# A change to a kernel

A Trainium2 kernel in Tile. Each change is traced through the code before it is run; then its result is given, and at the end why.

## The kernel

This version passes the check below. Parts that the changes do not touch are left out, as marked.

~~~python
from contextlib import ExitStack
import concourse.bass as bass
import concourse.tile as tile
from concourse import mybir
from concourse.masks import make_causal_mask, make_identity
from concourse._compat import with_exitstack
F32 = mybir.dt.float32
FR = mybir.dt.float32r
BF = mybir.dt.bfloat16
U32 = mybir.dt.uint32
I32 = mybir.dt.int32
AF = mybir.ActivationFunctionType
ALU = mybir.AluOpType
AX = mybir.AxisListType
P = 128
B, T, D = 4, 2048, 256
H, HD = 16, 16
NG = 4
BT = 512
HB = BT // 2
NQ = T // BT
NB = B * NQ
E, I = 16, 192
EW = 2 * 2 * I + 2 * D
N = B * T
TT = 512
REG = N + TT
NT = (4 * N + E * (TT - 1)) // TT
ROW = D + 4 + 4 + 8
VG = 4 * (HD + 1) + 16
SCALE = HD**-0.5
EPS = 1e-5
NEG = -1e30
class Budget:
    def __init__(self):
        self.bank, self.vector, self.pool = 1, 0.0, 0.0
    def step(self, vector, pool):
        self.bank = 1
        self.vector = min(self.vector + vector, 2.0)
        self.pool = min(self.pool + pool, 2.5)
    def has(self, need):
        bank, vector, pool = need
        return bank <= self.bank and (not vector or self.vector > 0) and (not pool or self.pool > 0)
    def take(self, need):
        bank, vector, pool = need
        self.bank -= bank
        self.vector -= vector
        self.pool -= pool
class Background:
    def __init__(self, budget):
        self.queue = []
        self.budget = budget
        self.need = (0, 0, 0)
        self.pulled = 0
    def add(self, gen):
        self.queue.append(gen)
        if len(self.queue) == 1:
            self.ready()
    def ready(self):
        if self.queue:
            self.need = next(self.queue[0])
    def pull(self, n=1):
        while n > 0 and self.queue:
            self.budget.take(self.need)
            n -= 1
            self.pulled += 1
            try:
                self.need = next(self.queue[0])
            except StopIteration:
                self.queue.pop(0)
                self.ready()
    def fill(self, n=99):
        while n > 0 and self.queue and self.budget.has(self.need):
            self.pull(1)
            n -= 1
    def drain(self):
        while self.queue:
            self.pull(1)
@with_exitstack
def adaln_attention_moe(
    ctx: ExitStack,
    tc: tile.TileContext,
    x: bass.AP,
    qkv_w: bass.AP,
    qkv_b: bass.AP,
    out_w: bass.AP,
    out_b: bass.AP,
    gate_w: bass.AP,
    gate_bias: bass.AP,
    w_all: bass.AP,
    c: bass.AP,
    wmod: bass.AP,
    rope: bass.AP,
    before: bass.AP,
    small: bass.AP,
    out: bass.AP,
):
    nc = tc.nc
    PSUM = bass.MemoryType.PSUM
    EN = mybir.EngineType
    const = ctx.enter_context(tc.tile_pool(name="const", bufs=1))
    dram = ctx.enter_context(tc.tile_pool(name="dram", bufs=1, space=bass.MemoryType.DRAM))
    ident = const.tile([P, P], F32, name="ident")
    make_identity(nc, ident)
    mhalf = const.tile([P, 4], F32, name="mhalf")
    nc.vector.memset(mhalf, -0.5)
    cT = const.tile([P, 2, B], F32, name="cT")
    nc.sync.dma_start(cT, c)
    gwT = const.tile([P, 2, E], F32, name="gwT")
    nc.sync.dma_start(gwT, gate_w)
    gbias = const.tile([P, E], F32, name="gbias")
    nc.sync.dma_start(gbias, gate_bias.partition_broadcast(P))
    bef = const.tile([P, E, E], F32, name="bef")
    nc.sync.dma_start(bef, before.partition_broadcast(P))
    sml = const.tile([P, 3, E], F32, name="sml")
    nc.sync.dma_start(sml, small.partition_broadcast(P))
    befb = const.tile([P, E, E], BF, name="befb")
    nc.vector.tensor_copy(befb, bef)
    iota, first, steps = (sml[:, k, :] for k in range(3))
    iota_p = const.tile([P, 1], F32, name="iota_p")
    nc.gpsimd.iota(iota_p, [[0, 1]], base=0, channel_multiplier=1, allow_small_or_imprecise_dtypes=True)
    earlier = const.tile([P, P], BF, name="earlier")
    nc.gpsimd.memset(earlier, 1.0)
    nc.gpsimd.affine_select(
        out=earlier, in_=earlier, compare_op=ALU.is_gt, fill=0.0, base=0,
        pattern=[[1, P]], channel_multiplier=-1,
    )
    ones = const.tile([P, P], BF, name="ones")
    nc.vector.memset(ones, 1.0)
    xs = dram.tile([E * REG, ROW], F32, name="xs")
    yd = dram.tile([4 * N + NT * TT, D], F32, name="yd")
    aside = const.tile([P, TT // P], F32, name="aside")
    nc.gpsimd.iota(
        aside, [[1, TT // P]], base=4 * N, channel_multiplier=TT // P,
        allow_small_or_imprecise_dtypes=True,
    )
    four = const.tile([P, 4], F32, name="four")
    nc.gpsimd.iota(
        four, [[4 * P, 4]], base=-1, channel_multiplier=4, allow_small_or_imprecise_dtypes=True
    )
    with tc.tile_pool(name="zero", bufs=1) as zp:
        zeros = zp.tile([P, TT // P, ROW], F32, name="zeros")
        nc.vector.memset(zeros, 0.0)
        nc.vector.memset(zeros[:, :, D : D + 4], -1.0)
        for e in range(E):
            nc.scalar.dma_start(
                xs[e * REG : e * REG + TT, :].rearrange("(p t) d -> p (t d)", p=P),
                zeros.rearrange("p t d -> p (t d)"),
            )
    mod = const.tile([P, 4, B], F32, name="mod")
    def gate(pool, g, name):
        sign = pool.tile(list(g.shape), F32, name=f"sign{name}")
        nc.vector.tensor_scalar(sign, g, 0.0, 2.0, ALU.is_ge, ALU.mult)
        nc.vector.tensor_scalar_add(sign, sign, -1.0)
        mag = pool.tile(list(g.shape), F32, name=f"mag{name}")
        nc.vector.tensor_scalar_mul(mag, g, -1.0)
        nc.vector.tensor_max(mag, mag, g)
        nc.vector.tensor_scalar_max(mag, mag, 0.25)
        nc.vector.tensor_mul(g, sign, mag)
    with tc.tile_pool(name="modw", bufs=1) as mw, tc.tile_pool(
        name="modp", bufs=1, space=PSUM
    ) as mp:
        wm = mw.tile([P, 2, 6 * D], F32, name="wm")
        nc.sync.dma_start(wm, wmod.rearrange("(k p) n -> p k n", p=P))
        sg = mw.tile([P, 2, B], F32, name="sg")
        nc.scalar.activation(sg, cT, AF.Sigmoid)
        nc.vector.tensor_mul(sg, sg, cT)
        pm = mp.tile([P, 4, B], F32, name="pm")
        for m in range(4):
            for k in range(2):
                nc.tensor.matmul(
                    pm[:, m, :],
                    lhsT=wm[:, k, m * P : (m + 1) * P],
# ... lines 174 to 179 left out
        rows = mw.tile([B, 4, D], F32, name="rows")
        for m in range(4):
            pr = mp.tile([B, D], F32, name=f"pr{m}")
            for k in range(2):
                nc.tensor.matmul(
                    pr,
                    lhsT=sg[:, k, :],
# ... lines 187 to 189 left out
                )
            nc.vector.tensor_copy(rows[:, m, :], pr)
        nc.vector.tensor_scalar_add(rows[:, 2, :], rows[:, 2, :], 1.0)
        gate(mw, rows[:, 0, :], "a")
        gate(mw, rows[:, 3, :], "b")
        rowd = dram.tile([B, 4 * D], F32, name="rowd")
        nc.sync.dma_start(rowd, rows.rearrange("b m d -> b (m d)"))
    x1d = [dram.tile([P, 4 * D], F32, name=f"x1d{n}") for n in range(NB)]
    hTd = [dram.tile([P, 2 * BT], F32, name=f"hTd{n}") for n in range(NB)]
    rowx = const.tile([P, NB, 4, 4], U32, name="rowx")
    run = const.tile([P, E], F32, name="run")
    nc.vector.tensor_copy(run, first)
    between = const.tile([1, 1], F32, name="between")
    def normalise(xb, pools, xn):
        mv = pools.tile([P, 4, 2], F32, tag="mv", name="mv")
        for t in range(4):
            yield 0, 0.6, 0
            st = pools.tile([P, 6], F32, tag="bst", name="bst")
# ... lines 208 to 210 left out
        rs = pools.tile([P, 4], F32, tag="rs", name="rs")
# ... lines 212 to 221 left out
    def transposed(rows, to, pools, psum, tag, evict):
        hT = pools.tile([P, 2, BT], F32, tag=to, name=to, bufs=1)
        for k in range(2):
            if k:
                yield 1, 0, 0
            pt = psum.tile([P, BT], F32, tag=tag, name="pt")
            for t in range(4):
                nc.tensor.transpose(
                    pt[:, t * P : (t + 1) * P], rows[:, t, k * P : (k + 1) * P], ident
                )
            evict(hT[:, k, :], pt, k)
        return hT
    def route(lg, tp):
        sc = tp.tile([P, 4, E], F32, tag="sc", name="sc")
# ... lines 236 to 239 left out
        sb = tp.tile([P, 4, E], F32, tag="sb", name="sb")
# ... lines 241 to 243 left out
        prs = tp.tile([P, 16, 6], F32, tag="prs", name="prs", bufs=1)
# ... lines 245 to 247 left out
        gs = tp.tile([P, 4, 4], F32, tag="gs", name="gs")
        nc.vector.tensor_reduce(gs.rearrange("p t g -> p (t g)"), prs, AX.X, ALU.max)
        yield 0, 0.8, 0
        def ranks(v, k, allowed):
# ... lines 252 to 255 left out
            gt = tp.tile(full, BF, tag=f"gt{k}", name=f"gt{k}", bufs=1)
# ... lines 257 to 259 left out
            eq = tp.tile(full, BF, tag=f"eq{k}", name=f"eq{k}", bufs=1)
# ... lines 261 to 272 left out
            rk = tp.tile([P, 4, k], F32, tag=f"rk{k}", name=f"rk{k}")
# ... lines 274 to 276 left out
        am = tp.tile([P, 4, E], BF, tag="am", name="am")
# ... lines 278 to 287 left out
        ch = tp.tile([P, 4, E], F32, tag="ch", name="ch")
        nc.vector.scalar_tensor_tensor(ch, re, 4.0, am, ALU.is_lt, ALU.mult)
        w = tp.tile([P, 4, E], F32, tag="w", name="w")
        nc.vector.tensor_mul(w, ch, sc)
        den = tp.tile([P, 4], F32, tag="den", name="den")
# ... lines 293 to 300 left out
    def send(n, xp, tp, psum, tag):
        yield 0, 0, 0
        row = xp.tile([P, 4, ROW], F32, tag="xs", name="row")
        xb = row[:, :, :D]
        nc.sync.dma_start(xb, x1d[n].rearrange("p (t d) -> p t d", d=D))
        if modbs[1] != n // NQ:
            modbs[1] = n // NQ
            modb = tp.tile([P, 2, D], F32, tag="modb", name="modb", bufs=1)
# ... lines 309 to 322 left out
        yield 1, 0, 0
        def evict(to, pt, k):
            nc.scalar.copy(to, pt)
        hT = yield from transposed(h, "hT2", tp, psum, tag, evict)
# ... lines 327 to 329 left out
        lg = psum.tile([P, 4, E], F32, tag=tag, name="lg")
# ... lines 331 to 341 left out
        chb = tp.tile([P, 4, E], BF, tag="chb", name="chb")
# ... lines 343 to 345 left out
        pk = psum.tile([P, 5, E], F32, tag=tag, name="pk")
        flat = chb.rearrange("p t e -> p (t e)")
        to = pk.rearrange("p t e -> p (t e)")
# ... lines 349 to 361 left out
        pos = tp.tile([P, 4, E], F32, tag="pos", name="pos")
# ... lines 363 to 365 left out
        full = [P, 4, 4, E]
        sel = tp.tile(full, F32, tag="sel", name="sel", bufs=1)
# ... lines 368 to 375 left out
        for of, to in (
            (pos.unsqueeze(2).to_broadcast(full), None),
            (w.unsqueeze(2).to_broadcast(full), row[:, :, D + 4 : D + 8]),
            (iotas, row[:, :, D : D + 4]),
        ):
            yield 0, 1.0, 0
            each = tp.tile(full, F32, tag="each", name="each", bufs=1)
            nc.vector.tensor_mul(each, sel, of)
            if to is None:
                got = tp.tile([P, 4, 4], F32, tag="got", name="got", bufs=1)
# ... lines 386 to 405 left out
    qd = [dram.tile([2 * NG * P, BT], F32, name=f"qd{n}") for n in range(NB)]
    kd = [dram.tile([2 * NG * P, BT], F32, name=f"kd{n}") for n in range(NB)]
    vd = [dram.tile([P, NG, 4, VG], F32, name=f"vd{n}") for n in range(NB)]
    with ExitStack() as actx:
        acst = actx.enter_context(tc.tile_pool(name="acst", bufs=1))
        kvp = actx.enter_context(tc.tile_pool(name="kv", bufs=3))
        xp = actx.enter_context(tc.tile_pool(name="xa", bufs=1))
        tp = actx.enter_context(tc.tile_pool(name="ta", bufs=2))
        ep = actx.enter_context(tc.tile_pool(name="ea", bufs=4))
        psp = actx.enter_context(tc.tile_pool(name="ps", bufs=3, space=PSUM))
        pop = actx.enter_context(tc.tile_pool(name="po", bufs=1, space=PSUM))
        wps = actx.enter_context(tc.tile_pool(name="wps", bufs=1, space=PSUM))
        actx.enter_context(tc.manual_schedule(engines={EN.PE, EN.Activation, EN.DVE, EN.Pool}))
        idb = acst.tile([P, P], BF, name="idb")
        nc.vector.tensor_copy(idb, ident)
        mask = acst.tile([P, 4, P], BF, name="mask")
# ... lines 422 to 424 left out
        pick = acst.tile([P, P], FR, name="pick")
# ... lines 426 to 428 left out
        wqkv = acst.tile([P, 2, 3 * D], F32, name="wqkv")
        nc.sync.dma_start(wqkv, qkv_w.rearrange("(k p) n -> p k n", p=P))
        bqkv = acst.tile([P, 3 * D], F32, name="bqkv")
        nc.sync.dma_start(bqkv, qkv_b.partition_broadcast(P))
        wo = acst.tile([P, 2, D], F32, name="wo")
        nc.sync.dma_start(wo, out_w)
        ob = acst.tile([P, D], F32, name="ob")
        nc.sync.dma_start(ob, out_b.partition_broadcast(P))
        rp = acst.tile([P, T // P, 2, 2, HD // 2], F32, name="rp")
        nc.sync.dma_start(rp, rope)
        mparts, mbs = [], []
        for n in range(2):
            t_ = acst.tile([P, 4, 4, 2 + NQ], F32, name=f"mparts{n}")
            nc.gpsimd.memset(t_, NEG)
            mparts.append(t_)
            t_ = acst.tile([P, 4, P], FR, name=f"mb{n}")
            nc.gpsimd.memset(t_.bitcast(F32), 0.0)
            mbs.append(t_)
        va_new = acst.tile([P, NG, 4, VG], F32, name="va")
# ... lines 448 to 451 left out
        def prologue(n):
            b, qb = divmod(n, NQ)
            yield 0, 0, 0
            xb = xp.tile([P, 4, D], F32, tag="xp", name="xb")
# ... lines 456 to 459 left out
            yield 1, 0, 0
            def evict(to, pt, k):
                nc.scalar.activation(
                    to,
                    pt,
                    AF.Identity,
                    bias=mod[:, k, b : b + 1],
                    scale=mod[:, 2 + k, b : b + 1],
                )
            hT = yield from transposed(xn, "hT", tp, wps, "w", evict)
            rest = None
            def lower(cols, whole, high, low):
                nc.gpsimd.tensor_tensor(
                    low[:, :, cols], whole, high[:, :, cols].bitcast(F32), ALU.subtract
                )
            def store(half, high, low):
                for c_ in range(4):
                    to = (qd, kd)[c_ // 2][n].rearrange("(h part d) t -> part h d t", part=4, d=HD)
                    to = to[:, 8 * (c_ % 2) : 8 * (c_ % 2) + 8]
                    for part in range(4):
                        of = (high, low, *((high, low) if c_ < 2 else (low, high)))[part]
                        nc.sync.dma_start(
                            to[part][:, :, half * HB : (half + 1) * HB], of[:, c_, :].bitcast(F32)
                        )
            for t in range(4):
                lT = [hT[:, k, t * P : (t + 1) * P] for k in range(2)]
                yield 1, 0.7, 0
                pq = wps.tile([P, BT], F32, tag="w", name="pq")
# ... lines 488 to 491 left out
                qk = tp.tile([P, 2 * D], F32, tag="qk", name="qk", bufs=1)
# ... lines 493 to 499 left out
                pv = wps.tile([P, D], F32, tag="w", name="pv")
# ... lines 501 to 512 left out
                for s in range(2):
                    yield 0, 0, 1.3
                    r_ = tp.tile(full, F32, tag=f"r{s}", name=f"r{s}", bufs=1)
# ... lines 516 to 527 left out
                pt = wps.tile([P, 4, P], F32, tag="w", name="ptq")
# ... lines 529 to 534 left out
                if t % 2 == 0:
                    high = tp.tile([P, 4, HB], FR, tag="high", name="high", bufs=1)
                    low = tp.tile([P, 4, HB], FR, tag="low", name="low", bufs=1)
                cols = slice(t % 2 * P, (t % 2 + 1) * P)
                nc.scalar.copy(high[:, :, cols], pt)
                whole = tp.tile([P, 4, P], F32, tag="whole", name="whole", bufs=1)
# ... lines 541 to 549 left out
        for n in range(NQ, NB, NQ):
            for pair in ((1, 2), (0, 3)):
                units += [[(n + k, g) for k in pair] for g in range(NG)]
        def pairs(rows, g):
            return rows[2 * g * P : (2 * g + 2) * P, :].rearrange("(q p) t -> p q t", p=P)
        def load(u):
            qt = kvp.tile([P, 2, 2, BT], FR, tag="qt", name="qt")
            for k, (n, g) in enumerate(units[u]):
                nc.sync.dma_start(qt[:, k].bitcast(F32), pairs(qd[n], g))
                qts[n, g] = qt[:, k]
            b, qb = divmod(n, NQ)
            kt = kvp.tile([P, 2, T], FR, tag="kt", name="kt")
            va = kvp.tile([P, T // P, VG], F32, tag="vg", name="vg")
            for kb in range(qb + 1):
                m = b * NQ + kb
                nc.sync.dma_start(
                    kt[:, :, kb * BT : (kb + 1) * BT].bitcast(F32), pairs(kd[m], g)
                )
                nc.sync.dma_start(va[:, 4 * kb : 4 * kb + 4, :], vd[m][:, g])
            for n, g in units[u]:
                kts[n, g], vas[n, g] = kt, va
        mts, turns = {}, []
        def row_max(n, g):
# ... lines 573 to 577 left out
            for q in range(2):
                def scores(ps, t, key, width, to, start=True, stop=True):
                    for half in range(2):
                        rows = slice(64 * half, 64 * half + 64)
                        nc.tensor.matmul(
                            ps[:, half, to : to + width],
                            lhsT=qt[rows, q, t * P : (t + 1) * P],
                            rhs=kt[rows, q, key : key + width],
                            start=start,
                            stop=stop,
                            skip_group_check=True,
                        )
                def best(ps, to, width):
                    nc.vector.tensor_reduce(to, ps[:, :, :width], AX.X, ALU.max)
                mine = parts[:, 2 * q : 2 * q + 2]
                for kb in range(qb):
                    for t in range(4):
                        yield 0, 1.15, 0
                        ps = psp.tile([P, 2, BT], F32, tag="s", name="ps")
# ... lines 597 to 599 left out
                ps = psp.tile([P, 2, BT], F32, tag="s", name="ps")
# ... lines 601 to 617 left out
                for t in range(1, 4):
                    yield 0, 0.15 + 0.27 * t, 0
                    ps = psp.tile([P, 2, BT], F32, tag="s", name="ps")
# ... lines 621 to 623 left out
            negm = tp.tile([P, 2, 2, 4], F32, tag="negm", name="negm")
# ... lines 625 to 635 left out
        def max_rows(n, g, mb):
            yield 0, 0, 0
            yield 1, 0, 0
            pm = wps.tile([P, BT], F32, tag="w", name="pmx")
            for t in range(4):
                nc.tensor.transpose(pm[:, t * P : (t + 1) * P], mb[:, t, :].bitcast(F32), ident)
            mt = tp.tile([P, BT], FR, tag="mt", name="mt", bufs=3)
            nc.scalar.copy(mt, pm)
            mts[n, g] = mt
        def max_pieces(unit):
            return sum(8 * (n % NQ + 1) + 1 for n, g in unit)
        atoks = {}
        def divided(n, g, osb):
            yield 1, 0.7, 0
            if g == 0:
                while len(atoks) > 1:
                    ends.pull(1)
                atoks[n] = tp.tile([P, 4, D], F32, tag="atok", name="atok")
            pt = wps.tile([P, 4, P], F32, tag="w", name="pot")
# ... lines 655 to 657 left out
            rl = tp.tile([P, 4, 4], F32, tag="rl", name="rl")
# ... lines 659 to 668 left out
        def finish(n):
            b = n // NQ
            yield 0, 0, 0
            if gates.get("batch") != b:
                gates["batch"] = b
                garow = tp.tile([P, D], F32, tag="garow", name="garow", bufs=1)
                nc.sync.dma_start(garow, rowd[b, :D].partition_broadcast(P))
                wog = tp.tile([P, 2, D], F32, tag="wog", name="wog", bufs=1)
# ... lines 677 to 679 left out
                obg = tp.tile([P, D], F32, tag="obg", name="obg", bufs=1)
# ... lines 681 to 683 left out
            xb = xp.tile([P, 4, D], F32, tag="xf", name="xb")
            nc.sync.dma_start(xb, x[n * BT : (n + 1) * BT, :].rearrange("(t p) d -> p t d", p=P))
            yield 1, 0, 0
            def evict(to, pt, k):
                nc.scalar.copy(to, pt)
            aT = yield from transposed(atoks[n], "aT", tp, wps, "w", evict)
# ... lines 690 to 696 left out
            for t2 in range(2):
                yield 1, 0.7, 0
                ps = wps.tile([P, 2, D], F32, tag="w", name="pj")
# ... lines 700 to 713 left out
        ahead, maxes, after_max, over, ends, after = (Background(budget) for _ in range(6))
        ahead.add(prologue(0))
        ahead.drain()
        PIECES = ahead.pulled
# ... lines 718 to 737 left out
        for u in range(len(units)):
            step = starts[u - 1] - (starts[u - 1] - starts[u - 2]) // 3 if u > 1 else 0
            if need[u] > marks[-1][1]:
                marks.append((step, need[u]))
        def due(at):
            for (a0, v0), (a1, v1) in zip(marks, marks[1:]):
                if at <= a1:
                    return int(-(-PIECES * (v0 + (v1 - v0) * (at - a0) / (a1 - a0)) // 1))
            return PIECES * marks[-1][1]
        def weigh(step):
            n, g, k_, nkt, off, es, va = step
            if k_ == 0:
                pos_[0] = pop.tile([P, BT], F32, tag="po", name="po")
# ... lines 751 to 759 left out
            if k_ == nkt - 1:
                over.drain()
                osb = tp.tile([P, BT], F32, tag="osb", name="osb", bufs=1)
# ... lines 763 to 765 left out
        at = 0
        held = None
        for u, unit in enumerate(units):
# ... lines 769 to 780 left out
            drawn = 0
            def draw(upto):
                nonlocal drawn
                want = min(left, -(-left * upto // sum(share)))
                n = min(int(want - drawn), 1 if want - drawn < 3 else 2)
                maxes.pull(n)
                drawn += n
            for s_, (n, g, k_, nkt, off) in enumerate(steps_):
# ... lines 789 to 795 left out
                es = [ep.tile([P, 2, BT], F32, tag="e", name="e") for q in range(2)]
                sts = [psp.tile([P, 2, BT], F32, tag="s", name="st") for q in range(2)]
                for q in range(2):
                    for h_ in range(2):
                        rows = slice(64 * h_ + 32 * q, 64 * h_ + 32 * q + 32)
                        nc.tensor.matmul(
                            sts[q][:, h_, off:], lhsT=pick[rows, :], rhs=mt[rows, off:],
                            start=True, stop=False,
                        )
                for q in range(2):
                    for h_ in range(2):
                        rows = slice(64 * h_, 64 * h_ + 64)
                        nc.tensor.matmul(
                            sts[q][:, h_, off:],
                            lhsT=kt[rows, q, k_ * P : (k_ + 1) * P],
                            rhs=qt[rows, q, off:],
                            start=False,
                            stop=True,
                        )
                for q in range(2):
# ... lines 816 to 818 left out
                    if k_ >= nkt - 4:
                        nc.gpsimd.affine_select(
                            out=es[q][:, :, off : off + P],
                            in_=es[q][:, :, off : off + P],
                            compare_op=ALU.is_ge,
                            fill=0.0,
                            base=0,
                            pattern=[[0, 2], [1, P]],
                            channel_multiplier=-1,
                        )
                draw(sum(share[:s_]) + (share[s_] / 2 if s_ < len(share) else 0))
                if held is not None:
                    weigh(held)
                draw(sum(share[: s_ + 1]))
                held = (n, g, k_, nkt, off, es, va)
                at += 1
                part = (BT - off) / BT
                budget.step(1.6 + 2.2 * part, (1.6 if k_ < nkt - 4 else 0.8) + 2.2 * part)
                over.fill(1)
                after_max.fill(1)
                ends.fill(2)
                if due(at) > ahead.pulled + 8:
                    ahead.pull(due(at) - ahead.pulled - 8)
                ahead.fill(due(at) - ahead.pulled)
                after.fill(3)
            maxes.drain()
# ... lines 845 to 847 left out
    wp = ctx.enter_context(tc.tile_pool(name="wexp", bufs=4))
    xp = ctx.enter_context(tc.tile_pool(name="xm", bufs=3))
    tp = ctx.enter_context(tc.tile_pool(name="tm", bufs=2))
    hp = ctx.enter_context(tc.tile_pool(name="hm", bufs=3))
    gup = ctx.enter_context(tc.tile_pool(name="gu", bufs=4, space=PSUM))
    yps = ctx.enter_context(tc.tile_pool(name="yps", bufs=1, space=PSUM))
    tps = ctx.enter_context(tc.tile_pool(name="tps", bufs=1, space=PSUM))
    def small_tile(name, shape):
        return tp.tile(shape, F32, name=name, bufs=1)
    nrow = small_tile("nrow", [P, E])
    nc.vector.tensor_sub(nrow, run, first)
    more = small_tile("more", [P, E, E])
    nc.vector.tensor_tensor(
        more,
        nrow.unsqueeze(2).to_broadcast([P, E, E]),
        steps.unsqueeze(1).to_broadcast([P, E, E]),
        ALU.is_gt,
    )
    ntile = small_tile("ntile", [P, E])
    nc.vector.tensor_reduce(ntile, more, AX.X, ALU.add)
    nc.vector.tensor_mul(more, bef, ntile.unsqueeze(1).to_broadcast([P, E, E]))
    upto = small_tile("upto", [P, E])
    nc.vector.tensor_reduce(upto, more, AX.X, ALU.add)
    nc.vector.tensor_add(upto, upto, ntile)
    shift = small_tile("shift", [P, E])
    nc.vector.scalar_tensor_tensor(shift, upto, float(TT), run, ALU.mult, ALU.subtract)
    last = small_tile("last", [P, 1])
    nc.vector.tensor_scalar_add(last, upto[:, E - 1 : E], -1.0)
    at = small_tile("at", [P, 1])
    nc.vector.tensor_tensor(at, last, iota_p, ALU.min)
    past = small_tile("past", [P, E])
    nc.vector.tensor_scalar(past, upto, at, None, ALU.is_le)
    tab = small_tile("tab", [P, 3])
    nc.vector.tensor_reduce(tab[:, 0:1], past, AX.X, ALU.add)
    mine = small_tile("mine", [P, E])
    nc.vector.tensor_scalar(mine, iota, tab[:, 0:1], None, ALU.is_equal)
    into = small_tile("into", [P, E])
    nc.vector.tensor_scalar(into, shift, -1.0, None, ALU.mult)
    nc.vector.tensor_mul(into, into, mine)
    nc.vector.tensor_reduce(tab[:, 1:2], into, AX.X, ALU.add)
    nc.vector.scalar_tensor_tensor(tab[:, 1:2], at, float(TT), tab[:, 1:2], ALU.mult, ALU.add)
    real = small_tile("real", [P, 1])
    nc.vector.tensor_tensor(real, last, iota_p, ALU.is_ge)
    nc.vector.tensor_scalar(tab[:, 2:3], tab[:, 0:1], 5.0, real, ALU.add, ALU.mult)
    nc.vector.tensor_scalar_add(tab[:, 2:3], tab[:, 2:3], -5.0)
    tabi = tp.tile([P, 3], I32, name="tabi", bufs=1)
    nc.vector.tensor_copy(tabi, tab)
    tabd = dram.tile([P, 3], I32, name="tabd")
    nc.sync.dma_start(tabd, tabi)
    table = tp.tile([P, P, 3], I32, name="table", bufs=1)
    nc.sync.dma_start(
        table.rearrange("p i c -> p (i c)"), tabd.rearrange("i c -> (i c)").partition_broadcast(P)
    )
    whose = tp.tile([P, P], F32, name="whose", bufs=1)
    nc.vector.tensor_copy(whose, table[:, :, 2])
    wts_, xts, xTs = {}, {}, {}
    issued = []
    def entry(i, k, high):
        with ExitStack() as s_:
            if issued:
                s_.enter_context(tc.issue_after(issued[-1].ins))
            return nc.sync.value_load(
                table[0:1, i, k : k + 1], min_val=0, max_val=high
            )
    def load(i):
        e = entry(i, 0, E - 1)
        wt = wp.tile([P, EW], F32, tag="wt", name="wt")
        nc.sync.dma_start(wt, w_all[bass.ds(e, 1), :, :].rearrange("o p n -> (o p) n"))
        r = entry(i, 1, E * REG - TT)
        xt = xp.tile([P, TT // P, ROW], F32, tag="xt", name="xt", bufs=5)
        d_ = nc.sync.dma_start(
            xt.rearrange("p t d -> p (t d)"),
            xs[bass.ds(r, TT), :].rearrange("(p t) d -> p (t d)", p=P),
        )
        issued.append(d_)
        wts_[i], xts[i] = wt, xt
    def turn(i):
        xt = xts[i]
        xT = tp.tile([P, 2, TT], F32, tag="xT", name="xT")
        for k in range(2):
            pt = tps.tile([P, TT], F32, tag=f"t{k}", name="ptx")
            for t in range(TT // P):
                nc.tensor.transpose(
                    pt[:, t * P : (t + 1) * P], xt[:, t, k * P : (k + 1) * P], ident
                )
            if k:
                nc.vector.tensor_copy(xT[:, k, :], pt)
            else:
                nc.scalar.copy(xT[:, k, :], pt)
        xTs[i] = xT
    def gate_up(wt, xT, cols):
        ps = gup.tile([P, TT], F32, tag="gu", name="gu")
        for k in range(2):
            nc.tensor.matmul(
                ps,
                lhsT=wt[:, k * 2 * I + cols : k * 2 * I + cols + P],
                rhs=xT[:, k, :],
                start=(k == 0),
                stop=(k == 1),
            )
        return ps
    def silu_mul(to, g, u):
        nc.scalar.activation(to, g, AF.Sigmoid)
        nc.vector.tensor_mul(to, to, g)
        nc.vector.tensor_mul(to, to, u)
    def inner_a(wt, xT):
        g, u = gate_up(wt, xT, 0), gate_up(wt, xT, P)
        ha = hp.tile([P, TT], F32, tag="ha", name="ha")
        silu_mul(ha, g, u)
        return ha
    def inner_b(wt, xT):
        gu = gate_up(wt, xT, 2 * P)
        hb = hp.tile([P, TT // 2], F32, tag="hb", name="hb")
        for half in range(2):
            cols = slice(half * TT // 2, (half + 1) * TT // 2)
            silu_mul(hb[64 * half : 64 * half + 64, :], gu[:64, cols], gu[64:, cols])
        return hb
    def outer(wt, ha, hb):
        pss = [yps.tile([P, 2, D], F32, tag=f"y{half}", name=f"y{half}") for half in range(2)]
        for half in range(2):
            for t in range(2):
                at_ = (2 * half + t) * P
                nc.tensor.matmul(
                    pss[half][:, t, :],
                    lhsT=ha[:, at_ : at_ + P],
                    rhs=wt[:, 4 * I : 4 * I + D],
                    start=(t == 0),
                    stop=False,
                    skip_group_check=True,
                )
        for t in range(2):
            for half in range(2):
                rows = slice(64 * half, 64 * half + 64)
                nc.tensor.matmul(
                    pss[half][:, t, :],
                    lhsT=hb[rows, t * P : (t + 1) * P],
                    rhs=wt[rows, 4 * I + D : 4 * I + 2 * D],
                    start=False,
                    stop=(t == 1),
                    skip_group_check=True,
                )
        return pss
    def give(i, ha, hb):
        xt = xts.pop(i)
        full = [P, TT // P, 4]
        picked = []
        for k, of in enumerate(
            (xt[:, :, D + 4 : D + 8], iota[:, 1:5].unsqueeze(1).to_broadcast(full))
        ):
            each = tp.tile(full, F32, tag=f"is{k}", name=f"is{k}")
            nc.vector.scalar_tensor_tensor(
                each, xt[:, :, D : D + 4], whose[:, i : i + 1], of, ALU.is_equal, ALU.mult
            )
            got = tp.tile([P, TT // P], F32, tag=f"of{k}", name=f"of{k}")
            nc.vector.tensor_reduce(got, each, AX.X, ALU.add)
            picked.append(got)
        w, slot = picked
        to = tp.tile([P, TT // P], U32, tag="to", name="to")
        there = tp.tile([P, TT // P], F32, tag="there", name="there")
        nc.vector.tensor_add(there, slot, xt[:, :, D + 8])
        nc.vector.scalar_tensor_tensor(
            there, there, float(i * TT), aside, ALU.subtract, ALU.subtract
        )
        nc.vector.scalar_tensor_tensor(there, slot, 0.0, there, ALU.is_gt, ALU.mult)
        nc.vector.scalar_tensor_tensor(to, there, float(i * TT), aside, ALU.add, ALU.add)
        yt = hp.tile([P, TT // P, D], F32, tag="yt", name="yt")
        pss = outer(wts_[i], ha, hb)
        for t in range(TT // P):
            ps = pss[t // 2][:, t % 2, :]
            if t < 2:
                nc.scalar.activation(yt[:, t, :], ps, AF.Copy, scale=w[:, t : t + 1])
            else:
                nc.vector.tensor_scalar(yt[:, t, :], ps, w[:, t : t + 1], None, ALU.mult)
        for t in range(TT // P):
            s_ = nc.gpsimd.indirect_dma_start(
                out=yd[:, :],
                out_offset=bass.IndirectOffsetOnAxis(ap=to[:, t : t + 1], axis=0),
                in_=yt[:, t, :],
                in_offset=None,
            )
            tc.declare_no_dep(s_.ins, group="results", reason="rows are distinct")
            tc.add_to_no_dep_group("results", s_.ins)
    for i in range(3):
        load(i)
    held = None
    with tc.manual_schedule(engines={EN.PE}):
        turn(0)
        for i in range(NT + 1):
            if i < NT:
                ha = inner_a(wts_[i], xTs[i])
                if i + 1 < NT:
                    turn(i + 1)
            if held is not None:
                give(*held)
                wts_.pop(i - 1)
            if i < NT:
                if i + 3 < NT:
                    load(i + 3)
                hb = inner_b(wts_[i], xTs.pop(i))
                held = (i, ha, hb)
    wsh = wp.tile([P, EW], F32, tag="wt", name="wsh")
    nc.sync.dma_start(wsh, w_all[E])
    for n in range(NB):
        if n % NQ == 0:
            gb = tp.tile([P, D], F32, tag="gb", name="gb")
            nc.sync.dma_start(gb, rowd[n // NQ, 3 * D :].partition_broadcast(P))
        hT = xp.tile([P, 2, BT], F32, tag="hTs", name="hTs")
        nc.sync.dma_start(hT.rearrange("p k t -> p (k t)"), hTd[n])
        xb = xp.tile([P, 4, D], F32, tag="xb", name="xm")
        nc.sync.dma_start(xb.rearrange("p t d -> p (t d)"), x1d[n])
        yg = xp.tile([P, 4, 4, D], F32, tag="yg", name="yg")
        nc.sync.dma_start(
            yg.rearrange("p t j d -> p t (j d)"),
            yd[4 * n * BT : 4 * (n + 1) * BT, :].rearrange("(t p j) d -> p t (j d)", p=P, j=4),
        )
        ha, hb = inner_a(wsh, hT), inner_b(wsh, hT)
        pss = outer(wsh, ha, hb)
        nc.vector.tensor_add(yg[:, :, :2], yg[:, :, :2], yg[:, :, 2:])
        acc = tp.tile([P, 4, D], F32, tag="acc", name="acc")
        nc.gpsimd.tensor_tensor(acc, yg[:, :, 0], yg[:, :, 1], ALU.add)
        for half in range(2):
            rows = slice(2 * half, 2 * half + 2)
            nc.vector.tensor_add(acc[:, rows], acc[:, rows], pss[half])
        nc.vector.tensor_mul(acc, acc, gb.unsqueeze(1).to_broadcast([P, 4, D]))
        nc.gpsimd.tensor_tensor(acc, acc, xb, ALU.add)
        nc.sync.dma_start(out[n * BT : (n + 1) * BT, :].rearrange("(t p) d -> p t d", p=P), acc)
def _rope():
    import numpy as np
    inv = np.float32(1.0) / np.float32(10000.0) ** (
        np.arange(0, HD, 2, dtype=np.float32) / np.float32(HD)
    )
    freqs = np.arange(T, dtype=np.float32)[:, None] * inv[None, :]
    both = np.concatenate([np.sin(freqs), np.cos(freqs)], axis=-1)
    sin, cos = both[:, ::2], both[:, 1::2]
    tab = np.stack([np.stack([cos, sin], 1), np.stack([-sin, cos], 1)], 1)
    return np.ascontiguousarray(tab.reshape(T // P, P, 2, 2, HD // 2).transpose(1, 0, 2, 3, 4))
def kernel(**inputs):
    import numpy as np
# ... lines 1086 to 1088 left out
    def rows_on_partitions(a):
        return a.reshape(-1, P, a.shape[-1]).transpose(1, 0, 2)
    def packed(w1, w3, w2):
        w1, w3 = rows_on_partitions(w1.T), rows_on_partitions(w3.T)
        w2 = np.concatenate([w2.T, w2.T[P:]])
        up = np.concatenate([w1[..., :P], w3[..., :P], w1[..., P:], w3[..., P:]], axis=2)
        return np.concatenate(
            [up.reshape(P, -1), rows_on_partitions(w2).reshape(P, -1)], axis=1
        )
    experts = [packed(*(v[f"ffn_w{i}"][e] for i in (1, 3, 2))) for e in range(E)]
    experts.append(packed(*(v[f"ffn_ws{i}"] for i in (1, 3, 2))))
    before = np.tril(np.ones((E, E), np.float32), -1)
    n_ = np.arange(E, dtype=np.float32)
    small = np.stack([n_, n_ * REG + TT, n_ * TT])
    arrays = {
        "x": v["attn_x"].reshape(B * T, D),
# ... lines 1105 to 1109 left out
        "gate_bias": v["ffn_gate_bias"],
        "w_all": np.stack(experts),
        "c": rows_on_partitions(v["c"].T),
        "wmod": v["wmod"],
# ... lines 1114 to 1119 left out
    args = [
        nc.dram_tensor(k, a.shape, mybir.dt.from_np(a.dtype), kind="ExternalInput").ap()
        for k, a in arrays.items()
    ]
    args.append(nc.dram_tensor("out", (B * T, D), F32, kind="ExternalOutput").ap())
# ... lines 1125 to 1129 left out
~~~

## The check

Each version is built for the chip and then run in the instruction-level simulator with its race detector on. The run must end, and the outputs must be finite and agree with the reference within bounds. A version can fail by a data race, a semaphore race, a deadlock, NaN or inf, wrong values, a read of memory that it has not written, or a refusal by the build. The simulator fills memory that was never written with NaN and refuses most reads of bytes that still belong to an earlier tile. Tile gives a tile its slot at its first write; tiles of one tag take their slots in the order in which the code first writes them, while other ready work may be reordered; a deadlock over slots is found when the kernel is built.

## Change 1, to the kernel above

~~~diff
--- before.py
+++ after.py
@@ -23,9 +23,11 @@
 E, I = 16, 192
 EW = 2 * 2 * I + 2 * D
 N = B * T
-TT = 512
+TT = 256
+TC = TT // P
 REG = N + TT
 NT = (4 * N + E * (TT - 1)) // TT
+NP = -(-NT // 2)
 ROW = D + 4 + 4 + 8
 VG = 4 * (HD + 1) + 16
 SCALE = HD**-0.5
@@ -128,10 +130,10 @@
     ones = const.tile([P, P], BF, name="ones")
     nc.vector.memset(ones, 1.0)
     xs = dram.tile([E * REG, ROW], F32, name="xs")
-    yd = dram.tile([4 * N + NT * TT, D], F32, name="yd")
-    aside = const.tile([P, TT // P], F32, name="aside")
+    yd = dram.tile([4 * N + 2 * NP * TT, D], F32, name="yd")
+    aside = const.tile([P, 2, TC], F32, name="aside")
     nc.gpsimd.iota(
-        aside, [[1, TT // P]], base=4 * N, channel_multiplier=TT // P,
+        aside, [[TT, 2], [1, TC]], base=4 * N, channel_multiplier=TC,
         allow_small_or_imprecise_dtypes=True,
     )
     four = const.tile([P, 4], F32, name="four")
@@ -139,7 +141,7 @@
         four, [[4 * P, 4]], base=-1, channel_multiplier=4, allow_small_or_imprecise_dtypes=True
     )
     with tc.tile_pool(name="zero", bufs=1) as zp:
-        zeros = zp.tile([P, TT // P, ROW], F32, name="zeros")
+        zeros = zp.tile([P, TC, ROW], F32, name="zeros")
         nc.vector.memset(zeros, 0.0)
         nc.vector.memset(zeros[:, :, D : D + 4], -1.0)
         for e in range(E):
@@ -873,60 +875,75 @@
     nc.vector.scalar_tensor_tensor(shift, upto, float(TT), run, ALU.mult, ALU.subtract)
     last = small_tile("last", [P, 1])
     nc.vector.tensor_scalar_add(last, upto[:, E - 1 : E], -1.0)
-    at = small_tile("at", [P, 1])
-    nc.vector.tensor_tensor(at, last, iota_p, ALU.min)
-    past = small_tile("past", [P, E])
-    nc.vector.tensor_scalar(past, upto, at, None, ALU.is_le)
-    tab = small_tile("tab", [P, 3])
-    nc.vector.tensor_reduce(tab[:, 0:1], past, AX.X, ALU.add)
-    mine = small_tile("mine", [P, E])
-    nc.vector.tensor_scalar(mine, iota, tab[:, 0:1], None, ALU.is_equal)
-    into = small_tile("into", [P, E])
-    nc.vector.tensor_scalar(into, shift, -1.0, None, ALU.mult)
-    nc.vector.tensor_mul(into, into, mine)
-    nc.vector.tensor_reduce(tab[:, 1:2], into, AX.X, ALU.add)
-    nc.vector.scalar_tensor_tensor(tab[:, 1:2], at, float(TT), tab[:, 1:2], ALU.mult, ALU.add)
-    real = small_tile("real", [P, 1])
-    nc.vector.tensor_tensor(real, last, iota_p, ALU.is_ge)
-    nc.vector.tensor_scalar(tab[:, 2:3], tab[:, 0:1], 5.0, real, ALU.add, ALU.mult)
-    nc.vector.tensor_scalar_add(tab[:, 2:3], tab[:, 2:3], -5.0)
-    tabi = tp.tile([P, 3], I32, name="tabi", bufs=1)
+    both = [P, 2, E]
+    which = small_tile("which", [P, 2])
+    for c_ in range(2):
+        nc.vector.tensor_scalar(which[:, c_ : c_ + 1], iota_p, 2.0, float(c_), ALU.mult, ALU.add)
+    at = small_tile("at", [P, 2])
+    nc.vector.tensor_scalar(at, which, last, None, ALU.min)
+    past = small_tile("past", both)
+    nc.vector.tensor_tensor(
+        past,
+        upto.unsqueeze(1).to_broadcast(both),
+        at.unsqueeze(2).to_broadcast(both),
+        ALU.is_le,
+    )
+    tab = small_tile("tab", [P, 2, 3])
+    nc.vector.tensor_reduce(tab[:, :, 0], past, AX.X, ALU.add)
+    mine = small_tile("mine", both)
+    nc.vector.tensor_tensor(
+        mine,
+        iota.unsqueeze(1).to_broadcast(both),
+        tab[:, :, 0].unsqueeze(2).to_broadcast(both),
+        ALU.is_equal,
+    )
+    nc.vector.tensor_mul(mine, mine, shift.unsqueeze(1).to_broadcast(both))
+    back = small_tile("back", [P, 2])
+    nc.vector.tensor_reduce(back, mine, AX.X, ALU.add)
+    nc.vector.scalar_tensor_tensor(tab[:, :, 1], at, float(TT), back, ALU.mult, ALU.subtract)
+    real = small_tile("real", [P, 2])
+    nc.vector.tensor_scalar(real, which, last, None, ALU.is_le)
+    nc.vector.scalar_tensor_tensor(tab[:, :, 2], tab[:, :, 0], 5.0, real, ALU.add, ALU.mult)
+    nc.vector.tensor_scalar_add(tab[:, :, 2], tab[:, :, 2], -5.0)
+    tabi = tp.tile([P, 2, 3], I32, name="tabi", bufs=1)
     nc.vector.tensor_copy(tabi, tab)
-    tabd = dram.tile([P, 3], I32, name="tabd")
-    nc.sync.dma_start(tabd, tabi)
-    table = tp.tile([P, P, 3], I32, name="table", bufs=1)
+    tabd = dram.tile([NP, 6], I32, name="tabd")
+    nc.sync.dma_start(tabd, tabi[:NP].rearrange("p c k -> p (c k)"))
+    table = tp.tile([P, NP, 2, 3], I32, name="table", bufs=1)
     nc.sync.dma_start(
-        table.rearrange("p i c -> p (i c)"), tabd.rearrange("i c -> (i c)").partition_broadcast(P)
+        table.rearrange("p i c k -> p (i c k)"),
+        tabd.rearrange("i c -> (i c)").partition_broadcast(P),
     )
-    whose = tp.tile([P, P], F32, name="whose", bufs=1)
-    nc.vector.tensor_copy(whose, table[:, :, 2])
+    whose = tp.tile([P, NP, 2], F32, name="whose", bufs=1)
+    nc.vector.tensor_copy(whose, table[:, :, :, 2])
     wts_, xts, xTs = {}, {}, {}
     issued = []
-    def entry(i, k, high):
+    def entry(i, c_, k, high):
         with ExitStack() as s_:
             if issued:
                 s_.enter_context(tc.issue_after(issued[-1].ins))
             return nc.sync.value_load(
-                table[0:1, i, k : k + 1], min_val=0, max_val=high
+                table[0:1, i, c_, k : k + 1], min_val=0, max_val=high
             )
     def load(i):
-        e = entry(i, 0, E - 1)
-        wt = wp.tile([P, EW], F32, tag="wt", name="wt")
-        nc.sync.dma_start(wt, w_all[bass.ds(e, 1), :, :].rearrange("o p n -> (o p) n"))
-        r = entry(i, 1, E * REG - TT)
-        xt = xp.tile([P, TT // P, ROW], F32, tag="xt", name="xt", bufs=5)
-        d_ = nc.sync.dma_start(
-            xt.rearrange("p t d -> p (t d)"),
-            xs[bass.ds(r, TT), :].rearrange("(p t) d -> p (t d)", p=P),
-        )
-        issued.append(d_)
+        wt = wp.tile([P, 2, EW], F32, tag="wt", name="wt")
+        xt = xp.tile([P, 2, TC, ROW], F32, tag="xt", name="xt", bufs=5)
+        for c_ in range(2):
+            e = entry(i, c_, 0, E - 1)
+            nc.sync.dma_start(wt[:, c_, :], w_all[bass.ds(e, 1), :, :].rearrange("o p n -> (o p) n"))
+            r = entry(i, c_, 1, E * REG - TT)
+            d_ = nc.sync.dma_start(
+                xt[:, c_].rearrange("p t d -> p (t d)"),
+                xs[bass.ds(r, TT), :].rearrange("(p t) d -> p (t d)", p=P),
+            )
+            issued.append(d_)
         wts_[i], xts[i] = wt, xt
     def turn(i):
-        xt = xts[i]
-        xT = tp.tile([P, 2, TT], F32, tag="xT", name="xT")
+        xt = xts[i].rearrange("p c t r -> p (c t) r")
+        xT = tp.tile([P, 2, 2 * TT], F32, tag="xT", name="xT")
         for k in range(2):
-            pt = tps.tile([P, TT], F32, tag=f"t{k}", name="ptx")
-            for t in range(TT // P):
+            pt = tps.tile([P, 2 * TT], F32, tag=f"t{k}", name="ptx")
+            for t in range(2 * TC):
                 nc.tensor.transpose(
                     pt[:, t * P : (t + 1) * P], xt[:, t, k * P : (k + 1) * P], ident
                 )
@@ -936,15 +953,17 @@
                 nc.scalar.copy(xT[:, k, :], pt)
         xTs[i] = xT
     def gate_up(wt, xT, cols):
-        ps = gup.tile([P, TT], F32, tag="gu", name="gu")
+        ps = gup.tile([P, 2 * TT], F32, tag="gu", name="gu")
         for k in range(2):
-            nc.tensor.matmul(
-                ps,
-                lhsT=wt[:, k * 2 * I + cols : k * 2 * I + cols + P],
-                rhs=xT[:, k, :],
-                start=(k == 0),
-                stop=(k == 1),
-            )
+            for c_ in range(2):
+                nc.tensor.matmul(
+                    ps[:, c_ * TT : (c_ + 1) * TT],
+                    lhsT=wt[:, c_, k * 2 * I + cols : k * 2 * I + cols + P],
+                    rhs=xT[:, k, c_ * TT : (c_ + 1) * TT],
+                    start=(k == 0 and c_ == 0),
+                    stop=(k == 1),
+                    skip_group_check=True,
+                )
         return ps
     def silu_mul(to, g, u):
         nc.scalar.activation(to, g, AF.Sigmoid)
@@ -952,14 +971,14 @@
         nc.vector.tensor_mul(to, to, u)
     def inner_a(wt, xT):
         g, u = gate_up(wt, xT, 0), gate_up(wt, xT, P)
-        ha = hp.tile([P, TT], F32, tag="ha", name="ha")
+        ha = hp.tile([P, 2 * TT], F32, tag="ha", name="ha")
         silu_mul(ha, g, u)
         return ha
     def inner_b(wt, xT):
         gu = gate_up(wt, xT, 2 * P)
-        hb = hp.tile([P, TT // 2], F32, tag="hb", name="hb")
+        hb = hp.tile([P, TT], F32, tag="hb", name="hb")
         for half in range(2):
-            cols = slice(half * TT // 2, (half + 1) * TT // 2)
+            cols = slice(half * TT, (half + 1) * TT)
             silu_mul(hb[64 * half : 64 * half + 64, :], gu[:64, cols], gu[64:, cols])
         return hb
     def outer(wt, ha, hb):
@@ -970,7 +989,7 @@
                 nc.tensor.matmul(
                     pss[half][:, t, :],
                     lhsT=ha[:, at_ : at_ + P],
-                    rhs=wt[:, 4 * I : 4 * I + D],
+                    rhs=wt[:, half, 4 * I : 4 * I + D],
                     start=(t == 0),
                     stop=False,
                     skip_group_check=True,
@@ -981,7 +1000,7 @@
                 nc.tensor.matmul(
                     pss[half][:, t, :],
                     lhsT=hb[rows, t * P : (t + 1) * P],
-                    rhs=wt[rows, 4 * I + D : 4 * I + 2 * D],
+                    rhs=wt[rows, half, 4 * I + D : 4 * I + 2 * D],
                     start=False,
                     stop=(t == 1),
                     skip_group_check=True,
@@ -989,36 +1008,45 @@
         return pss
     def give(i, ha, hb):
         xt = xts.pop(i)
-        full = [P, TT // P, 4]
+        full = [P, 2, TC, 4]
+        here = tp.tile(full, F32, tag="here", name="here")
+        nc.vector.tensor_tensor(
+            here,
+            xt[:, :, :, D : D + 4],
+            whose[:, i, :].unsqueeze(2).unsqueeze(3).to_broadcast(full),
+            ALU.is_equal,
+        )
         picked = []
         for k, of in enumerate(
-            (xt[:, :, D + 4 : D + 8], iota[:, 1:5].unsqueeze(1).to_broadcast(full))
+            (
+                xt[:, :, :, D + 4 : D + 8],
+                iota[:, 1:5].unsqueeze(1).unsqueeze(2).to_broadcast(full),
+            )
         ):
             each = tp.tile(full, F32, tag=f"is{k}", name=f"is{k}")
-            nc.vector.scalar_tensor_tensor(
-                each, xt[:, :, D : D + 4], whose[:, i : i + 1], of, ALU.is_equal, ALU.mult
-            )
-            got = tp.tile([P, TT // P], F32, tag=f"of{k}", name=f"of{k}")
+            nc.vector.tensor_mul(each, here, of)
+            got = tp.tile([P, 2, TC], F32, tag=f"of{k}", name=f"of{k}")
             nc.vector.tensor_reduce(got, each, AX.X, ALU.add)
             picked.append(got)
         w, slot = picked
-        to = tp.tile([P, TT // P], U32, tag="to", name="to")
-        there = tp.tile([P, TT // P], F32, tag="there", name="there")
-        nc.vector.tensor_add(there, slot, xt[:, :, D + 8])
+        to = tp.tile([P, 2, TC], U32, tag="to", name="to")
+        there = tp.tile([P, 2, TC], F32, tag="there", name="there")
+        nc.vector.tensor_add(there, slot, xt[:, :, :, D + 8])
         nc.vector.scalar_tensor_tensor(
-            there, there, float(i * TT), aside, ALU.subtract, ALU.subtract
+            there, there, float(2 * i * TT), aside, ALU.subtract, ALU.subtract
         )
         nc.vector.scalar_tensor_tensor(there, slot, 0.0, there, ALU.is_gt, ALU.mult)
-        nc.vector.scalar_tensor_tensor(to, there, float(i * TT), aside, ALU.add, ALU.add)
-        yt = hp.tile([P, TT // P, D], F32, tag="yt", name="yt")
+        nc.vector.scalar_tensor_tensor(to, there, float(2 * i * TT), aside, ALU.add, ALU.add)
+        w, to = w.rearrange("p c t -> p (c t)"), to.rearrange("p c t -> p (c t)")
+        yt = hp.tile([P, 2 * TC, D], F32, tag="yt", name="yt")
         pss = outer(wts_[i], ha, hb)
-        for t in range(TT // P):
+        for t in range(2 * TC):
             ps = pss[t // 2][:, t % 2, :]
             if t < 2:
                 nc.scalar.activation(yt[:, t, :], ps, AF.Copy, scale=w[:, t : t + 1])
             else:
                 nc.vector.tensor_scalar(yt[:, t, :], ps, w[:, t : t + 1], None, ALU.mult)
-        for t in range(TT // P):
+        for t in range(2 * TC):
             s_ = nc.gpsimd.indirect_dma_start(
                 out=yd[:, :],
                 out_offset=bass.IndirectOffsetOnAxis(ap=to[:, t : t + 1], axis=0),
@@ -1032,21 +1060,22 @@
     held = None
     with tc.manual_schedule(engines={EN.PE}):
         turn(0)
-        for i in range(NT + 1):
-            if i < NT:
+        for i in range(NP + 1):
+            if i < NP:
                 ha = inner_a(wts_[i], xTs[i])
-                if i + 1 < NT:
+                if i + 1 < NP:
                     turn(i + 1)
             if held is not None:
                 give(*held)
                 wts_.pop(i - 1)
-            if i < NT:
-                if i + 3 < NT:
+            if i < NP:
+                if i + 3 < NP:
                     load(i + 3)
                 hb = inner_b(wts_[i], xTs.pop(i))
                 held = (i, ha, hb)
-    wsh = wp.tile([P, EW], F32, tag="wt", name="wsh")
-    nc.sync.dma_start(wsh, w_all[E])
+    wsh = wp.tile([P, 2, EW], F32, tag="wt", name="wsh")
+    for c_ in range(2):
+        nc.sync.dma_start(wsh[:, c_, :], w_all[E])
     for n in range(NB):
         if n % NQ == 0:
             gb = tp.tile([P, D], F32, tag="gb", name="gb")
~~~

### Trace

1. The hunks in order.
- Constants: `TT` 512→256, `TC` = 2, `REG` = 8192+256 = 8448, `NT` = (32768+16·255)//256 = 143, `NP` = 72.
- `yd` becomes 32768+36864 rows; `aside` becomes [P,2,2] with a two-level iota.
- `zeros` becomes [P,2,272].
- Table: `which`, `at`, `real`, `back` [P,2]; `past`, `mine` [P,2,16]; `tab`, `tabi` [P,2,3]; `tabd` [72,6]; `table` [P,72,2,3]; `whose` [P,72,2].
- `load`: tag `wt` doubles to [P,2,1280]; `xt` [P,2,2,272]; four `value_load` and four DMAs per trip.
- `turn`: `xT`, `pt` keep 512 columns.
- `gate_up`: two column groups in one `gu` bank, `start` once.
- `inner_a`, `inner_b`: widths rewritten, still 512 and 256.
- `outer`: `rhs` indexed by `half`.
- `give`: new tag `here`, 4-D tiles, offset `2 * i * TT`.
- Loop runs to `NP`; `wsh` gets two DMAs.

2. Does `steps` still count all tiles of an expert? `small` builds `steps` as `n_ * TT` for n in 0..15: 0, 256, …, 3840. `more` is `nrow > steps`, and `ntile` sums it, so `ntile` = min(16, ceil(nrow/256)). With `TT` = 512 the steps ran to 7680 and covered 8192 = N rows, every token an expert can get. Now they cover 4096 rows. The mean load is 4·8192/16 = 2048. An expert with more than 4096 rows would get 16 tiles only; its range ends at `run`, so the earliest rows would be skipped, their `yd` rows never written, and the final `yg` load would read NaN. This needs one expert chosen by more than half the tokens, twice the mean. The routing lines (route, send) are partly left out and the inputs are not printed, so this is a possible fault, dependent on data, not a certain one.

3. Tile count. Each expert needs at most (nrow+255)/256 tiles, the sum at most 143 ≤ 2·72 = 144 entries. `which` = 2p+c: partition 0 holds tiles 0, 1; partition 71 holds 142, 143. `tabi[:NP]` sends exactly these 72 partitions to `tabd`, 6 words each, and `table` reads 432 words.

4. Table values. `at` = min(which, last). `tab[:,:,0]` counts experts with `upto <= at`; since at ≤ upto[15]−1 the count is at most 15. `tab[:,:,1]` = at·256 − shift[e], with shift = upto·256 − run, that is run − (upto−at)·256, the same value as the old `into` form. Example: e=0, nrow=2100, `first`=256, run=2356, upto=9. Tile 0 starts at 2356−2304 = 52, tile 8 at 2100 and ends at 2356. The lowest start is above first−256 = e·REG, inside the 256 rows that `zeros` wrote. The highest start is at most 15·8448+256+8192−256 = 16·8448−256, the `max_val`. `real` = which ≤ last, so unreal tiles get (e+5)·0−5 = −5. All three columns of `tab` are written before `tensor_copy(tabi, tab)`; column 0 is written before `mine` reads it.

5. Operands there: `last` is a [P,1] fp32 pointer scalar, all inputs sit in SBUF from partition 0, all on VectorE. `whose` copies a strided int32 view [P,72,2] to fp32. In `give`, `here` is [P,2,2,4], three free dims, with a stride-0 broadcast; left-out-free lines of `send` declare `full = [P, 4, 4, E]` of the same rank, and the Trainium skill ("SBUF — State Buffer") describes an operand as a 4-D layout of step and count pairs. The former 3-D `scalar_tensor_tensor` was split into `tensor_tensor` and `tensor_mul`; the remaining ones work on [P,2,2].

6. Does `gate_up` accumulate correctly with one `start`? The Trainium skill ("PSUM — Partial Sum Buffer") states that a first matmul clears the written-bits of the whole bank on the quadrants it writes, that later matmuls overwrite where bits are clear and add where set, and that matmuls start and complete in program order. `ps` is 512 fp32, one bank, all 128 partitions. k=0,c=0: clears, writes columns 0:256. k=0,c=1: bits clear, overwrites 256:512. k=1,c=0 and c=1: add. The groups use disjoint columns, as that page requires. The order is held by `manual_schedule(engines={EN.PE})` in the expert loop. In the shared-expert loop no manual schedule stands; k=0,c=0 is the first write traced for the tile and has the same or fewer inputs pending, apart from `wsh[:, 1]`, which is loaded after `wsh[:, 0]`. How the scheduler orders two ready matmuls on disjoint columns is not printed; `outer` carries the same `start=(t == 0)` dependence outside the block, and c=0 is traced first.

7. Layout through the expert. `xt` viewed as `(c t)`: block index 2c+t, row p·2+t of tile c. `xT` columns c·256+t·128+p. `gate_up` pairs `wt[:, c_]` with columns c·256 onward. `ha[:, at_]` with at_ = (2·half+t)·128 lies in tile `half`, matched by `wt[:, half, …]`. `hb[64*half:…]` takes `gu` columns half·256 onward, tile `half` again, matched by `wt[rows, half, …]`; the two row tiles write `y0` and `y1`, separate banks. In `give`, t=0..3 reads `pss[t // 2][:, t % 2]` and the flattened `w`, `to` at 2c+t. These agree. For the shared expert both halves of `wsh` hold `w_all[E]`, and `hT` is [P,2,512].

8. Are scatter rows distinct? `aside` = 4N + 2p + 256c + t. Rows with slot 0 go to 2i·256 + aside: trip 0 covers 32768..33279, trip 71 covers 32768+36352 up to 32768+36352+256+254+1 = 69631, the last row of 69632. Values stay below 2^24. Padding rows carry id −1, never equal to e or −5. A real token appears once per expert, in one tile with `real` = 1; repeats of the last tile get −5 and go aside.

9. Slots. `wt` has 4: loads 0,1,2 first; at trip i, `give(i-1)` is traced before `load(i + 3)`, so live tiles are i..i+3. Both DMAs into a tile precede its readers by tracked dependency. `xt` has 5 slots with the same four live. `wsh` is traced after the last `give`. `here` has 2 slots and dies inside `give`. PSUM: 4+2+2 = 8 banks, unchanged.

10. SBUF in the expert phase, KiB per partition: `wt` 4×10 = 40 (was 20); `xt` 5×4.25 = 21.25; `hTs` 12, `xb` 12, `yg` 48; `xT` 8, `acc` 8, `gb` 2, tables and small tiles about 5; `ha` 6, `hb` 3, `yt` 12; constants about 4. About 181, under roughly 208.

11. Registers. Each `load` now takes four `value_load` values instead of two, 288 in all against 158. `entry` queues each behind `issued[-1]`, updated per half, so about two values are live at a time. Register limits: the Trainium skill does not say.

12. Weighing. No fault is certain on the printed lines. The possible ones rank: the 4096-row cap of step 2, which needs an expert at twice the mean load and would leave `yd` rows unwritten; then a builder refusal of a new operand form. The riskiest new access is the shared `gu` bank, closed by `start=(k == 0 and c_ == 0)` with disjoint columns. The forecast is a pass, with skewed routing the main risk.

Verdict before the run: it passes the check (chance of passing: 66 in 100).

### Result

The version produced NaN or inf.

~~~text
NonfiniteError: yd_87 has 403456 nan elements, 76.953125%
~~~

## Trying a fix

Step 2 found this fault. In `yd_87`, 403456 / 0.76953125 = 524288 elements, one `yg` load of 2048 rows of 256. The NaN fill 1576 whole rows, likely those of experts above the 4096 rows that 16 `steps` cover; a repair must count 32 thresholds.

~~~diff
--- before.py
+++ after.py
@@ -868,4 +868,14 @@
     ntile = small_tile("ntile", [P, E])
     nc.vector.tensor_reduce(ntile, more, AX.X, ALU.add)
+    nc.vector.tensor_scalar_add(nrow, nrow, -float(E * TT))
+    nc.vector.tensor_tensor(
+        more,
+        nrow.unsqueeze(2).to_broadcast([P, E, E]),
+        steps.unsqueeze(1).to_broadcast([P, E, E]),
+        ALU.is_gt,
+    )
+    rest = small_tile("rest", [P, E])
+    nc.vector.tensor_reduce(rest, more, AX.X, ALU.add)
+    nc.vector.tensor_add(ntile, ntile, rest)
     nc.vector.tensor_mul(more, bef, ntile.unsqueeze(1).to_broadcast([P, E, E]))
     upto = small_tile("upto", [P, E])
~~~

The second pass compares `nrow` - 4096 with the same 16 steps, so `ntile` counts up to 32 tiles and covers all 8192 rows. The total stays at most 143, within 144 entries. `rest` adds 64 bytes per partition, and `nrow` has no later reader. The remaining risk is a second fault hidden behind the NaN, such as the order of matmuls in the shared `gu` bank outside the manual schedule. Chance of passing: 88 in 100.

The patched version passed the check.

The pass confirms that the 16-threshold cap caused the failure; it does not show which experts or which block were affected, and the patched version was not run on a chip. The patch cures the fault and gives up nothing of the change: `ntile` can now reach N/TT = 32. A separate 32-entry table of steps, passed in from `kernel`, would also do. That the NaN form whole rows was inferred from the count.

## Why change 1 failed

The rule comes from the code: an expert's tiles end at `run` (`shift` = upto·TT − run), so rows beyond the counted tiles are the earliest ones and are never loaded or scattered. The thresholds must therefore span every row an expert can hold. Before the change E·TT = 8192 = N protected these lines.

A chip would be harmed too (not run): `yg` would sum unwritten DRAM rows into `out` in place of expert results.

The trace in hindsight. Step 2 found the fault and its arithmetic holds, but it closed with "a possible fault, dependent on data, not a certain one". Step 12 then forecast "a pass, with skewed routing the main risk". Step 2 left the load open; the forecast then took it, without support in the code, that no expert passes 4096 rows.

The printed code is sized for the worst case: `REG = N + TT` gives each expert room for all N tokens. The same `gbias` is broadcast to every partition, so it can push all tokens toward the same experts. A broken worst-case bound with no line restoring it should have decided the forecast.

Step 8's "A real token appears once per expert, in one tile with `real` = 1" is false under the cap, since skipped rows appear in no tile. The builder refusal ranked second in step 12 did not occur.

To carry over. When a tile size shrinks in a routed-expert kernel, recount every fixed-length table scaled by it (thresholds × tile size) against the most rows one expert can receive. If the new product falls below that bound and no other line makes up the difference, treat it as a fault rather than trusting the mean load.
